# A change to a kernel

A Trainium2 kernel in raw Bass. Each change is traced through the code before it is run; then its result is given, and at the end why.

## The inputs

From the reference program:

~~~python
kernel_name = 'mk_seq_preln_d2_jaxref_r8_a732f0'
~~~

The reference program's inputs, by name, type and shape:

~~~text
L0_attn_resid_pre: float32 [2, 512, 256]
L0_attn_W_Q: float32 [16, 256, 128]
L0_attn_W_K: float32 [16, 256, 128]
L0_attn_W_V: float32 [16, 256, 128]
L0_attn_W_O: float32 [16, 128, 256]
L0_attn_b_Q: float32 [16, 128]
L0_attn_b_K: float32 [16, 128]
L0_attn_b_V: float32 [16, 128]
L0_attn_b_O: float32 [256]
L0_ffn_gate_weight: float32 [16, 256]
L0_ffn_expert_bias: float32 [16]
L0_ffn_gate_proj: float32 [16, 128, 256]
L0_ffn_up_proj: float32 [16, 128, 256]
L0_ffn_down_proj: float32 [16, 256, 128]
L0_ffn_shared_gate: float32 [128, 256]
L0_ffn_shared_up: float32 [128, 256]
L0_ffn_shared_down: float32 [256, 128]
L1_attn_q_w: float32 [256, 256]
L1_attn_k_w: float32 [256, 256]
L1_attn_v_w: float32 [256, 256]
L1_attn_q_b: float32 [256]
L1_attn_k_b: float32 [256]
L1_attn_v_b: float32 [256]
L1_attn_out_w: float32 [256, 256]
L1_attn_out_b: float32 [256]
L1_ffn_gate_w: float32 [16, 256]
L1_ffn_expert_bias: float32 [16]
L1_ffn_w_gate: float32 [16, 128, 256]
L1_ffn_w_up: float32 [16, 128, 256]
L1_ffn_w_down: float32 [16, 256, 128]
L1_ffn_sw_gate: float32 [128, 256]
L1_ffn_sw_up: float32 [128, 256]
L1_ffn_sw_down: float32 [256, 128]
~~~

## The kernel

This version passes the check below. Parts that the changes do not touch are left out, as marked.

~~~python
import itertools
from contextlib import ExitStack
import numpy as np
import concourse.bass as bass
from concourse import mybir
ALU = mybir.AluOpType
ACT = mybir.ActivationFunctionType
AX = mybir.AxisListType
F32 = mybir.dt.float32
F32R = mybir.dt.float32r
BF16 = mybir.dt.bfloat16
P = 128
B, S, D = 2, 512, 256
T = B * S
NT = T // P
QT = S // P
DC = D // P
# ... lines 18 to 22 left out
E, I = 16, 128
# ... lines 24 to 29 left out
H1, DH1 = 16, 16
# ... lines 31 to 43 left out
def build_program(nc, a, out):
    es = ExitStack()
    with es:
        sems = {}
        def sem(name):
            if name not in sems:
                sems[name] = es.enter_context(nc.semaphore(name))
            return sems[name]
        cursor = [(nc.sbuf_base + 31) // 32 * 32]
        def sb(name, shape, dt=F32):
            t = nc.alloc_sbuf_tensor_at(name, shape, dt, offset=cursor[0])
            size = int(np.prod(shape[1:])) * (2 if dt == BF16 else 4)
            cursor[0] += (size + 31) // 32 * 32
            return t
# ... lines 58 to 62 left out
        xT_lo = sb("xT_lo", [P, DC, T], F32R)
# ... lines 64 to 74 left out
        region = cursor[0]
# ... lines 76 to 79 left out
        wqk = [sb(f"wqk_{p}", [P, 2, DC, DH0], F32R) for p in ("hi", "lo")]
        wv_raw = sb("wv_raw", [P, DC, DH0])
        wv = [sb(f"wv_{p}", [P, 2, DC, 2, DH0], F32R) for p in ("hi", "lo")]
        wo_raw = sb("wo_raw", [P, D])
        wo = [sb(f"wo_{p}", [P, D], F32R) for p in ("hi", "lo")]
# ... lines 85 to 99 left out
        z0 = [sb(f"z0_{p}", [P, S], F32R) for p in ("hi", "lo")]
        l0_end = cursor[0]
        def ffn_large(r, f):
            r.ew = [sb(f"ew{f}_{p}", [P, EW_SLOTS, 3 * D], F32R) for p in ("hi", "lo")]
# ... lines 104 to 107 left out
            r.hid = [sb(f"hid{f}_{p}", [P, 2, S], F32R) for p in ("hi", "lo")]
        def ffn_small(r):
            r.gw = [sb(f"gw_{p}", [P, DC, E], F32R) for p in ("hi", "lo")]
# ... lines 111 to 129 left out
            r.wrec = sb("wrec", [P, QT])
            r.cw = sb("cw", [P, 2, QT, E])
            r.cwT = sb("cwT", [E, S])
            r.sexp = sb("sexp", [E, S])
# ... lines 134 to 147 stand in the diff
        ffn_large(ff[1], 1)
        assert cursor[0] <= early1_end
        cursor[0] = early1_end
        qs = sb("qs", [P, 6, S], F32R)
        ks = sb("ks", [P, 6, S], F32R)
        nm1 = sb("nm1", [P, 2, 4 * QT])
        nm_s = sb("nm_s", [P, 2, 8 * QT], F32R)
# ... lines 155 to 161 stand in the diff
        bv_rows = sb("bv_rows", [P, H0 * DH0])
# ... lines 163 to 168 stand in the diff
        zst = sb("zst", [P, 2, S])
        znT = sb("znT", [P, QT, 2, 4 * DH1])
        zc = sb("zc", [P, B * DC, S])
        e1 = sb("e1", [P, 2 * QT, S])
        assert cursor[0] <= late_end
        ps = es.enter_context(nc.psum_tensor("ps", [P, 8, BANK], F32))
        cw_dram = [nc.dram_tensor(f"cw_dram{k}", (E, T), F32).ap() for k in range(2)]
# ... lines 176 to 178 left out
        def wait(eng, name, value):
            if not known(value) or value > 0:
                eng.wait_ge(sem(name), value)
        def valid(n, count):
            return not known(n) or 0 <= n < count
        def ln_stats(dve, k, h):
# ... lines 185 to 195 left out
            dve.tensor_scalar(vareps[:, tiles.start:tiles.stop], meanvar[:, tiles.start:tiles.stop, 1], LN_EPS, None,
                              ALU.add).then_inc(sem("ln_var"), 1)
        def ln_xn(dve, k, h):
            dve.wait_ge(sem("ln_rstd"), 2 * k + h + 1)
            for t in range(h * QT, (h + 1) * QT):
                dve.tensor_scalar(xn[:, t, :], x[:, t, :], meanvar[:, t, 0:1], rstd[:, t:t + 1],
                                  ALU.subtract, ALU.mult).then_inc(sem("xn"), 1)
# ... lines 203 to 207 left out
        def ln_low(dve, k, h):
            for c in range(DC):
                g = DC * h + c
                dve.wait_ge(sem("xT_hi"), 2 * DC * k + g + 1)
                dve.tensor_tensor(xT_lo[:, c, h * S:(h + 1) * S], ps[:, ln_bank(k, h, c), :],
                                  fp(xT_hi[:, c, h * S:(h + 1) * S]), ALU.subtract).then_inc(sem("xT_lo"), 1)
# ... lines 214 to 221 left out
        def ln_pe(pe, k, halves=(0, 1)):
            if k == 0:
                pe.wait_ge(sem("ident"), 16)
            for h in halves:
                for c in range(DC):
                    pe.wait_ge(sem("xn"), k * NT + QT * (h + 1))
                    if (k, h) in RING_T:
                        bank_wait(pe, "xT", DC * (2 * k + h) + c)
# ... lines 230 to 240 left out
        SPOT = {3: (4, 0), 2: (3, 0), 0: (3, 3 * P), 1: (2, 0)}
        TSPOT = {0: (7, 0), 1: (3, P), 3: (3, 0), 2: (4, 2 * P)}
# ... lines 243 to 249 left out
        def a0_pe(pe, i):
# ... lines 251 to 261 left out
            if valid(i + 1, N0):
                n = i + 1
                wait(pe, "q_rot", 2 * n + 2)
                for qi in QORDER:
# ... lines 266 to 268 left out
                    bank, col = SPOT[qi]
# ... lines 270 to 285 left out
            if valid(i, N0):
# ... lines 287 to 289 left out
                for g, js in enumerate(TGROUP):
                    if g:
                        wait(pe, "sgn", of_tile(min(n + 2, N0) if known(n) else n + 2, (0, 3)[g - 1]))
                    for j in js:
                        bank, col = TSPOT[j]
# ... lines 295 to 324 left out
        def a0_act(act, i):
            if valid(i + 2, N0):
                n = i + 2
                for t in range(2):
                    wait(act, "q_ps", of_pair(n + 1, t))
                    wait(act, "q_sin", of_pair(n, t))
                    act.activation(q_in[:, t, :], ps[:, 5 + t, :], ACT.Identity,
                                   bias=bqkv0[:, t, bass.ds(n, 1)]).then_inc(sem("q_ev"), 1)
# ... lines 333 to 337 left out
            if valid(i + 1, N0):
                n = i + 1
                for qi in QORDER:
# ... lines 341 to 344 left out
                    bank, col = SPOT[qi]
# ... lines 346 to 349 left out
            if valid(i, N0):
                n = i
                wait(act, "pv", n)
                for g, js in enumerate(TGROUP):
                    wait(act, "wT_ps", of_group(n + 1, g))
                    for j in js:
                        bank, col = TSPOT[j]
# ... lines 357 to 366 left out
            if valid(i + 1, N0):
                n = i + 1
                for qi in QORDER:
                    wait(act, "nmax", of_tile(n + 1, qi))
                    wait(act, "w", of_tile(n, qi))
                    act.activation(ex[:, qi, ROW[qi]], sabs[:, qi, ROW[qi]], ACT.Exp,
                                   bias=nmax[:, qi:qi + 1]).then_inc(sem("ex"), 1)
# ... lines 374 to 386 left out
        def v_rows(dve, i):
            if valid(pair_head(i), N0):
                n = pair_head(i)
                col = (n % H0 if known(n) else n - batch[0] * H0) * DH0
# ... lines 391 to 394 left out
                dve.tensor_tensor(v0[:, slot_of(2 - odd()), 2 * odd():2 * odd() + 2, :],
                                  ps[:, 2, :].rearrange("p (t d) -> p t d", t=2),
                                  bv_rows[:, bass.ds(col, 2 * DH0)].unsqueeze(1).broadcast_to([P, 2, 2 * DH0]),
                                  ALU.add).then_inc(sem("v0"), 1)
        def a0_dve(dve, i):
            if valid(i + 2, N0):
                n = i + 2
                for t in range(2):
                    wait(dve, "q_ev", of_pair(n + 1, t))
                    dve.scalar_tensor_tensor(out=ps[:, 5 + t, :], in0=ps[:, 5 + t, :], scalar=bqkv0[:, t, bass.ds(n, 1)],
                                             in1=cos0[:, :], op0=ALU.add, op1=ALU.mult).then_inc(sem("q_cos"), 1)
                for t in range(2):
# ... lines 407 to 409 left out
                    dve.tensor_tensor(q_rot[:, par(2), t, :], ps[:, 5 + t, :], q_sin[:, t, :], ALU.add).then_inc(sem("q_rot"), 1)
# ... lines 411 to 425 left out
            if valid(i + 1, N0):
                n = i + 1
                wait(dve, "den", 4 * n + 4)
                dve.tensor_scalar(dene[:, :], den[:, :], 1e-6, None, ALU.add).then_inc(sem("dene"), 1)
# ... lines 430 to 435 left out
            if valid(i + 1, N0):
# ... lines 437 to 439 left out
                for qi in QORDER:
                    dve.scalar_tensor_tensor(out=w[:, qi, ROW[qi]], in0=ex[:, qi, ROW[qi]], scalar=rden[:, qi:qi + 1],
                                             in1=sgn[:, par(1), qi, ROW[qi]], op0=ALU.mult, op1=ALU.mult).then_inc(sem("w"), 1)
# ... lines 443 to 450 left out
        def a0_pool(pool, i):
# ... lines 452 to 455 left out
            if valid(i + 2, N0):
                n = i + 2
                for t in range(2):
                    wait(pool, f"swap{t}", 32 * (n + 1))
                    wait(pool, "q_rot", of_pair(n, t))
                    pool.tensor_tensor(q_sin[:, t, :], q_sw[:, t, :], sin0[:, :], ALU.mult).then_inc(sem("q_sin"), 1)
# ... lines 462 to 486 left out
        def a0_sp(sp, i):
# ... lines 488 to 493 left out
            if valid(i + 2, N0):
                n = i + 2
                for t in range(2):
                    wait(sp, "q_ev", of_pair(n + 1, t))
                    for o in range(2):
                        sp.dma_start(q_sw[o:P:2, t, :], q_in[1 - o:P:2, t, :]).then_inc(sem(f"swap{t}"), 16)
# ... lines 500 to 526 left out
        def a0_steps(eng, step, at=None, i=-4):
# ... lines 528 to 552 left out
        def a0_at_pool(pool, i):
            if i == -3:
                pool.wait_ge(sem("tab0"), 80)
            if H0 - 5 <= i < H0 - 1:
# ... lines 557 to 559 left out
                pool.tensor_tensor(x[:, t:t + 2, :], x[:, t:t + 2, :],
                                   bo_row[:, 0, :].unsqueeze(1).broadcast_to([P, 2, D]), ALU.add).then_inc(sem("x_bo0"), 1)
# ... lines 562 to 621 left out
                pe.wait_ge(sem("xT_lo"), 2 * DC)
# ... lines 623 to 782 left out
        def logits(pe, f, h):
            pe.wait_ge(sem("xT_lo"), DC * (2 * (2 * f + 1) + h + 1))
            if h == 0:
                wait_f(pe, f, "gw_lo", 1)
            if (f, h) == (1, 0):
                bank_wait(pe, "logits", 0)
# ... lines 789 to 793 left out
        def score_turn(pe, f, h):
            wait_f(pe, f, "score_e", h + 1)
            if (f, h) == (1, 0):
                bank_wait(pe, "scoreT", 0)
# ... lines 798 to 800 left out
        def cw_turn(pe, f, h):
# ... lines 802 to 804 left out
            if (f, h) == (1, 0):
                bank_wait(pe, "cwT", 0)
# ... lines 807 to 817 left out
        def cw_weighted(dve, i):
# ... lines 819 to 823 left out
            dve.tensor_tensor(ff[0].guw[:, i % 2, :], ff[0].gu[:, i % 2, :], ps[:, SPREAD_BANK[r], :], ALU.mult).then_inc(sem("guw"), 1)
        def gate(pe, f, i):
            m, h = ITEMS[i]
            pe.wait_ge(sem("xT_lo"), DC * (2 * (2 * f + 1) + h + 1))
# ... lines 828 to 846 left out
        def down(pe, f, i):
            m, h = ITEMS[i]
            wait_f(pe, f, "hid_lo", i + 1)
            if m == 0:
                wait_f(pe, f, "score_rd", h + 1)
                wait_f(pe, f, "cwT", h + 1 if (f, h) != (0, 0) else 0)
                if (f, h) == (1, 0):
                    pe.wait_ge(sem("znT"), QUADS - 1)
# ... lines 855 to 910 left out
        def silu_done(eng, f, n):
            if n > TANH_ITEMS[f]:
                wait_f(eng, f, "silu", n - TANH_ITEMS[f])
            elif n > 0:
                eng.wait_ge(sem("gate_half"), TANH_ITEMS[0] * f + n)
        def silu_by_tanh(dve, f, i):
            half = ff[f].gu[:, i % 2, :]
            dve.wait_ge(sem("tanh"), TANH_ITEMS[0] * f + i + 1)
            dve.scalar_tensor_tensor(out=half, in0=half, scalar=1.0, in1=ps[:, gu_pair(f, i)[0], :],
                                     op0=ALU.add, op1=ALU.mult).then_inc(sem("gate_half"), 1)
# ... lines 921 to 929 left out
        def ew_high(eng, f, i):
            wait_f(eng, f, f"ew_ld{i % RAW_SLOTS}", 16 * (i // RAW_SLOTS + 1))
            wait_f(eng, f, "y", i + 1 - EW_SLOTS)
# ... lines 933 to 972 left out
        def weighted(pool, f, i):
# ... lines 974 to 979 left out
            pool.tensor_tensor(ff[f].guw[:, i % 2, :], ff[f].gu[:, i % 2, :], ff[f].cwb[:, r % CWB_SLOTS, :],
                               ALU.mult).then_inc(sem("guw"), 1)
# ... lines 982 to 997 left out
        def gated(dve, f, i):
# ... lines 999 to 1002 left out
            dst = ff[f].gu
            if ITEMS[i][0] == 0:
                wait_f(dve, f, "hid_lo", i - 1)
                dst = ff[f].guw
            if i < TANH_ITEMS[f]:
                dve.scalar_tensor_tensor(out=dst[:, i % 2, :], in0=ff[f].gu[:, i % 2, :], scalar=0.5, in1=ps[:, gu_pair(f, i)[1], :],
                                         op0=ALU.mult, op1=ALU.mult).then_inc(sem("gu"), 1)
            else:
                dve.tensor_tensor(dst[:, i % 2, :], ff[f].gu[:, i % 2, :], ps[:, gu_pair(f, i)[1], :], ALU.mult).then_inc(sem("gu"), 1)
# ... lines 1012 to 1015 left out
        def y_to_x(dve, f, h):
            wait_f(dve, f, "y", M * (h + 1))
            for k in range(2):
                t = QT * h + 2 * k
                dve.tensor_tensor(x[:, t:t + 2, :], x[:, t:t + 2, :],
                                  ps[:, Y_BANK[f, h][k], :].rearrange("p (t d) -> p t d", t=2), ALU.add).then_inc(sem("x_add"), 1)
# ... lines 1022 to 1056 left out
        def ffn_route(dve, f):
# ... lines 1058 to 1078 left out
            for h in range(2):
# ... lines 1080 to 1082 left out
                dve.tensor_scalar(r.onep[:, :, :], ps[:, SCORET_BANK[f, h], 0:QT * E].rearrange("p (t e) -> p t e", t=QT),
                                  1.0, None, ALU.add).then_inc(sem("score_rd"), 1)
# ... lines 1085 to 1139 left out
                dve.scalar_tensor_tensor(out=r.cw[:, h, :, :], in0=r.chosen[:, :, :], scalar=ROUTE_SCALE[f],
                                         in1=r.wrec[:, :].unsqueeze(2).broadcast_to([P, QT, E]),
                                         op0=ALU.mult, op1=ALU.mult).then_inc(sem("cw"), 1)
                yield
        GROUPS1 = [(t, mt, h) for h in range(2) for mt in range(DC) for t in range(2)]
        QUADS = N1 // 2
        HEADS = 4
        TILES = QUADS * HEADS * QT
        STEPS = QUADS * QT
        SLOTS = 6
        LEAD = 7
        WARM_MAX = range(26, 32)
        LOW_DVE = 4
        S_BANKS = 3
        S_BANK = (3, 0, 1)
        PV_BANK = 2
# ... lines 1156 to 1172 stand in the diff
        STEP_LN, STEP_T0, STEP_LOGIT = 21, 24, 25
        STEP_SPLIT = {21: 0, 22: 1, 23: 2, 27: 3, 28: 4}
        STEP_ITEM = {26: 0, 27: 1, 29: 2, 30: 3, 31: 4}
        STEP_CWT = 28
        TAIL_ZT, TAIL_ZC, TAIL_Y = 5, 6, 7
        def tile_at(n):
            quad, r = divmod(n, HEADS * QT)
# ... lines 1180 to 1194 left out
        def bank_order():
            order = []
            def step(k, j):
                if has_tile(k):
                    order.append(("max", HEADS * (k + LEAD) + j))
                if taken_at(k, j) is not None:
                    order.append(("taken", taken_at(k, j)))
                if zT_at(k, j) is not None:
                    order.append(("zT", zT_at(k, j)))
# ... lines 1204 to 1210 stand in the diff
                for j in range(2):
                    if i in ROW_LEAD:
# ... lines 1213 to 1219 stand in the diff
                    if i in ROW_LEAD:
                        step(ROW_LEAD[i], j)
            rows = len(order)
            for k in range(STEPS):
                for j in range(HEADS):
                    step(k, j)
                order.extend(("y", t) for t in STEP_Y.get(k, ()))
# ... lines 1227 to 1236 left out
            for place, entry in enumerate(order):
                if entry in LATE_BANK:
                    banks[entry] = LATE_BANK[entry]
                    continue
                if place == rows:
                    n = 0
                banks[entry] = (ROW_RING if place < rows else STEP_RING)[n % 4]
# ... lines 1244 to 1250 stand in the diff
            same = [entry for entry in ORDER[:place] if BANK_OF[entry] == BANK_OF[kind, n]]
            if same:
# ... lines 1253 to 1261 stand in the diff
            for part in range(2):
                if part == 0:
                    sp.wait_ge(sem("qk1_hi"), g + 1)
                elif g < LOW_DVE:
                    sp.wait_ge(sem("qk1_lo_dve"), g + 1)
                else:
                    sp.wait_ge(sem("qk1_lo_pool"), g - LOW_DVE + 1)
# ... lines 1269 to 1274 stand in the diff
        def maxima(sp, quad):
            sp.wait_ge(sem("nmT"), quad + 1)
            for pair in range(2):
                for part in range(2):
                    sp.dma_start(fp(qs[ROWS_S + part:P:STK, (2 * quad + pair) % SLOTS, :]),
                                 fp(nmT[part * 16 + pair * 8:part * 16 + pair * 8 + 8, quad % 2, :])
                                 ).then_inc(sem(f"nm_st{quad % 2}"), 16)
        def a1_row_sp(sp, i):
            if i in ONES_AT:
                ones_sp(sp, *ONES_AT[i])
            if i in W1_LOAD_AT:
                part = W1_LOAD_AT[i]
                sp.wait_ge(sem("x_add"), 4)
                sp.dma_start(w1_raw[:, part, :, :], a["w1"][:, part]).then_inc(sem(f"w1_ld{part // 2}"), 16)
            if i == TAB1_AT:
                for dst, name in ((cos1, "cos1"), (sin1, "sin1")):
# ... lines 1291 to 1303 stand in the diff
            sp.wait_ge(sem("st_ps"), HEADS * QT * (quad + 1))
            for n in range(2 * quad + SLOTS, 2 * quad + SLOTS + 2):
                load(sp, n)
        def a1_sp(sp):
# ... lines 1308 to 1322 stand in the diff
            maxima(sp, 5)
# ... lines 1324 to 1351 stand in the diff
            slot, rows = head_rows(quad, j, ROWS_S)
            if n % 8 == 0:
                pe.wait_ge(sem(f"stage_ld{slot}"), 32 * ((2 * quad + j // 2) // SLOTS + 1))
            bank_wait(pe, "max", n)
            if n in WARM_MAX:
                warm(pe, 2, BANK_OF["max", n], xT_hi[:, 0, :])
            pe.matmul(ps[:, BANK_OF["max", n], :], qs[rows, slot, qi * P:(qi + 1) * P], ks[rows, slot, :],
                      start=True, stop=True).then_inc(sem("s1"), 1)
        def taken_pe(pe, quad):
            pe.wait_ge(sem("nm_lo"), quad + 1)
            bank_wait(pe, "taken", quad)
            pe.transpose(ps[0:2 * HEADS * QT, BANK_OF["taken", quad], 0:P], fp(nm_s[:, quad % 2, :]), ident[:, :]
                         ).then_inc(sem("nmT_ps"), 1)
        def zT_pe(pe, quad):
            pe.wait_ge(sem("zst"), quad + 1)
            if quad < QUADS - 1:
                bank_wait(pe, "zT", quad)
            bank = BANK_OF["zT", quad] if quad < QUADS - 1 else ZT_TAIL
            for i in range(QT):
                last = pe.transpose(ps[:, bank, i * P:(i + 1) * P], zst[:, quad % 2, i * P:(i + 1) * P], ident[:, :])
            last.then_inc(sem("zT"), 1)
        def zc_pe(pe, ch):
            pe.wait_ge(sem("znT"), 2 * ch + 2)
            if ch < B * DC - 1:
                bank_wait(pe, "zc", ch)
            bank = BANK_OF["zc", ch] if ch < B * DC - 1 else ZC_TAIL
# ... lines 1378 to 1380 left out
        def slot_pe(pe, k, j):
            if has_tile(k):
                maximum_pe(pe, HEADS * (k + LEAD) + j)
            if taken_at(k, j) is not None:
                taken_pe(pe, taken_at(k, j))
            if zT_at(k, j) is not None:
                zT_pe(pe, zT_at(k, j))
# ... lines 1388 to 1400 stand in the diff
                for j in (0, 1) if part == 0 else (2, 3):
# ... lines 1402 to 1408 stand in the diff
            quad, kt = divmod(s, QT)
            if s == 0 and j == 0:
                pe.wait_ge(sem("max"), HEADS * LEAD)
            if kt == 0 and j == 0:
                pe.wait_ge(sem("vx_one"), quad // QT + 1)
                wait(pe, "zst", quad)
                pe.wait_ge(sem("v1"), quad // QT * 2 + 2)
            pe.wait_ge(sem("e1"), HEADS * s + j + 1)
            pe.matmul(ps[2 * DH1 * j:2 * DH1 * (j + 1), PV_BANK, :], vx[quad // QT][:, kt, HEADS * (quad % QT) + j, :],
                      e1[:, s % 2 * HEADS + j, :], start=kt == 0, stop=kt == QT - 1, skip_group_check=True).then_inc(sem("pv1"), 1)
# ... lines 1419 to 1421 left out
        def a1_tail_pe(pe, i):
            if i == TAIL_ZT:
                pe.wait_ge(sem("e1"), HEADS * STEPS)
# ... lines 1425 to 1427 left out
            if i == TAIL_Y:
                pe.wait_ge(sem("zc"), B * DC)
                for t in range(QT):
                    y_pe(pe, QT + t, t // 2, t % 2 * D)
        def a1_pe(pe):
            def scores(n):
# ... lines 1434 to 1438 left out
                if n == 0:
                    pe.wait_ge(sem("max"), HEADS * (LEAD - 1) + 1)
# ... lines 1441 to 1447 left out
            for s in range(STEPS):
# ... lines 1449 to 1461 left out
                        gate(pe, 1, item)
                    if item is not None and j == 2:
                        up(pe, 1, item)
# ... lines 1465 to 1471 stand in the diff
                    ln_pe(pe, 2, (1,))
                if s == STEP_T0:
                    ln_pe(pe, 3, (0,))
                if s == STEP_CWT:
# ... lines 1476 to 1481 stand in the diff
            if g == 4:
                act.wait_ge(sem("stk_st"), 16 * 3 * 4)
            act.activation(qk1[0][:, t, mt, :], rr[:, g % 2, :], ACT.Copy).then_inc(sem("qk1_hi"), 1)
        def take(act, quad):
            act.wait_ge(sem("nmT_ps"), quad + 1)
            wait(act, f"nm_st{quad % 2}", 64 * (quad // 2))
            act.activation(nmT[:, quad % 2, :], ps[0:2 * HEADS * QT, BANK_OF["taken", quad], 0:P], ACT.Copy).then_inc(sem("nmT"), 1)
        def chunk(act, ch):
            act.wait_ge(sem("zcT"), ch + 1)
            act.activation(zc[:, ch, :], ps[:, BANK_OF["zc", ch] if ch < B * DC - 1 else ZC_TAIL, :], ACT.Copy).then_inc(sem("zc"), 1)
        def read_out(act, quad):
            act.wait_ge(sem("pv1"), HEADS * QT * (quad + 1))
            wait(act, "zT", quad - 1)
            act.activation(zst[:, quad % 2, :], ps[:, PV_BANK, :], ACT.Copy).then_inc(sem("zst"), 1)
        def w1_high(act, part):
            act.wait_ge(sem(f"w1_ld{part // 2}"), 32)
            act.activation(w1[0][:, part, :, :], w1_raw[:, part, :, :], ACT.Copy).then_inc(sem("w1_hi"), 1)
        def w1_low(dve, part):
            dve.wait_ge(sem("w1_hi"), part + 1)
            dve.tensor_tensor(w1[1][:, part, :, :], w1_raw[:, part, :, :], fp(w1[0][:, part, :, :]),
                              ALU.subtract).then_inc(sem("w1_lo"), 1)
        def a1_row_act(act, i):
            if i in W1_AT:
                w1_high(act, W1_AT[i])
            if i == ROW_T:
# ... lines 1507 to 1512 stand in the diff
            if i == TAIL_ZC:
                chunk(act, B * DC - 1)
        def a1_act(act):
            for s in range(STEPS):
                for j in range(HEADS):
                    n = HEADS * s + j
                    act.wait_ge(sem("st_ps"), n + 1)
                    wait(act, "pv1", HEADS * (s - 2) + j + 1)
                    act.activation(e1[:, s % 2 * HEADS + j, :], ps[:, S_BANK[n % S_BANKS], :], ACT.Exp, scale=SCALE1).then_inc(sem("e1"), 1)
                    if j == 1 and s % QT == 0 and s > 0:
                        read_out(act, s // QT - 1)
                if taken_at(s, TAKEN_AT) is not None:
# ... lines 1525 to 1530 stand in the diff
                    ln_act(act, 2, (1,))
                if s == STEP_T0:
                    ln_act(act, 3, (0,))
# ... lines 1534 to 1547 left out
                if s in STEP_SPLIT:
                    if STEP_SPLIT[s] == 0:
                        act.wait_ge(sem("v1"), 4)
                    ew_high_act(act, 1, STEP_SPLIT[s])
        def low(eng, g):
            t, mt, h = GROUPS1[g]
# ... lines 1554 to 1567 stand in the diff
                               bo_row[:, 1, :].unsqueeze(1).broadcast_to([P, QT, D]), ALU.add).then_inc(sem("x_bo"), 1)
        def a1_row_pool(pool, i):
            if i == ROW_ONE:
# ... lines 1571 to 1578 stand in the diff
            ln_pool(pool, 2, (1,))
# ... lines 1580 to 1587 stand in the diff
            ln_xn(pool, 3, 0)
            gw_low(pool, 1)
            for i in range(3):
                ew_low(pool, 1, i)
            for i in range(3, 5):
                ew_low(pool, 1, i)
            for i in range(1, 5):
# ... lines 1595 to 1610 stand in the diff
                              ps[:, BANK_OF["v", v], :].rearrange("p (t h d) -> p t h d", t=2, h=H1),
                              bv1[:, :].rearrange("p (h d) -> p h d", h=H1).unsqueeze(1).broadcast_to([P, 2, H1, DH1]),
                              ALU.add).then_inc(sem("v1"), 1)
        def maximum_dve(dve, n):
            quad, j, qi = tile_at(n)
            col = j * QT + qi
            dve.wait_ge(sem("s1"), n + 1)
            dve.tensor_reduce(nm1[:, quad % 2, col:col + 1], ps[:, BANK_OF["max", n], :], AX.X, ALU.max,
# ... lines 1619 to 1626 left out
        def normal(dve, quad):
            zt = ps[:, BANK_OF["zT", quad] if quad < QUADS - 1 else ZT_TAIL, :].rearrange("p (i j d) -> p i j d", i=QT, j=HEADS)
            dve.wait_ge(sem("zT"), quad + 1)
            dve.reciprocal(rd[:, :, :], zt[:, :, :, DH1]).then_inc(sem("rd"), 1)
            dve.wait_ge(sem("rd"), quad + 1)
            wait(dve, "zcT", quad // 2)
            dve.tensor_tensor(znT[:, :, quad % 2, :].rearrange("p i (j d) -> p i j d", j=HEADS), zt[:, :, :, 0:DH1],
                              rd[:, :, :].unsqueeze(3).broadcast_to([P, QT, HEADS, DH1]), ALU.mult).then_inc(sem("znT"), 1)
        def slot_dve(dve, k, j):
            if has_tile(k):
                maximum_dve(dve, HEADS * (k + LEAD) + j)
# ... lines 1638 to 1652 stand in the diff
                    low(dve, ROW_HIGH[i])
                if i in W1_AT:
                    w1_low(dve, W1_AT[i])
            if i in ROW_LEAD:
                for j in (0, 1) if part == 0 else (2, 3):
                    slot_dve(dve, ROW_LEAD[i], j)
        def a1_tail_dve(dve, i):
# ... lines 1660 to 1663 left out
            if i == TAIL_Y:
                for k in range(2):
# ... lines 1666 to 1668 left out
                    dve.tensor_tensor(x[:, t:t + 2, :], x[:, t:t + 2, :],
                                      ps[:, k, :].rearrange("p (t d) -> p t d", t=2), ALU.add).then_inc(sem("x_add"), 1)
        def a1_dve(dve):
            def y_add(t, bank):
                dve.wait_ge(sem("y1"), t + 1)
                dve.tensor_tensor(x[:, t, :], x[:, t, :], ps[:, bank, 0:D], ALU.add).then_inc(sem("y_add"), 1)
                if t % 2 == 1:
                    dve.wait_ge(sem("y_add"), t + 1)
# ... lines 1677 to 1709 left out
        def _(sp):
# ... lines 1711 to 1719 left out
            for dst, name in ((cos0, "cos0"), (sin0, "sin0")):
                sp.dma_start(dst[:, :], a[name]).then_inc(sem("tab0"), 16)
# ... lines 1722 to 1733 left out
        def _(pe):
# ... lines 1735 to 1741 left out
            pe.wait_ge(sem("xT_lo"), DC)
# ... lines 1743 to 1770 left out
def _rope_tables():
    pos = np.arange(S, dtype=np.float32)
    inv0 = (1.0 / np.float32(10000.0) ** (np.arange(0, DH0, 2, dtype=np.float32) / np.float32(DH0))).astype(np.float32)
    f0 = (pos[None, :] * inv0[:, None]).astype(np.float32)
    cos0, sin0 = np.repeat(np.cos(f0), 2, 0), np.repeat(np.sin(f0), 2, 0)
# ... lines 1776 to 1783 stand in the diff
        return m.reshape(-1, P, m.shape[-1]).transpose(1, 0, 2)
    i = {k: np.asarray(v) for k, v in i.items()}
    d = {"x": i["L0_attn_resid_pre"].reshape(T, D), "ident": np.eye(P, dtype=np.float32)}
    d["cos0"], d["sin0"], d["cos1"], d["sin1"] = _rope_tables()
    def heads(wt):
        return wt.reshape(H0, DC, P, DH0).transpose(0, 2, 1, 3)
    d["wqk0"] = np.stack([heads(i["L0_attn_W_Q"]), heads(i["L0_attn_W_K"])], axis=2)
    d["wv0"] = heads(i["L0_attn_W_V"])
    d["wo0"] = i["L0_attn_W_O"].reshape(H0, DH0, D)
    bias = np.stack([i["L0_attn_b_Q"], i["L0_attn_b_K"], i["L0_attn_b_V"]])
    d["bqkv0"] = np.tile(bias.transpose(2, 0, 1), (1, 1, B))
    d["bo0"] = i["L0_attn_b_O"].reshape(DC, P).T
    lower = np.arange(GROUPS)[None, :] < np.arange(GROUPS)[:, None]
    d["lower4"] = lower.astype(np.float32).reshape(-1)
    names = (("gate_weight", "expert_bias", "gate_proj", "up_proj", "down_proj", "shared_gate", "shared_up", "shared_down"),
             ("gate_w", "expert_bias", "w_gate", "w_up", "w_down", "sw_gate", "sw_up", "sw_down"))
    for f in range(2):
        gate_w, ebias, g, u, dn, sg, su, sd = (i[f"L{f}_ffn_{n}"] for n in names[f])
        d[f"gw{f}"] = chunks(gate_w.T)
        d[f"ebias{f}"] = ebias
# ... lines 1804 to 1814 stand in the diff
def kernel(**inputs):
    import concourse.bacc as bacc
    from concourse.bass_utils import run_bass_kernel_spmd
# ... lines 1818 to 1820 left out
    out = nc.dram_tensor("out", (T, D), F32, kind="ExternalOutput").ap()
# ... lines 1822 to 1824 left out
~~~

## The check

Each version is built for the chip and then run in the instruction-level simulator with its race detector on. The run must end, and the outputs must be finite and agree with the reference within bounds. A version can fail by a data race, a semaphore race, a deadlock, NaN or inf, wrong values, a read of memory that it has not written, or a refusal by the build. The simulator fills memory that was never written with NaN and refuses most reads of bytes that still belong to an earlier tile. The race detector takes semaphore waits and drains, with what follows from them, as order. Queue order serves between TensorE's matmuls and transposes, except in the row-tile case below; on another engine it does not order a compute instruction's write after an earlier compute instruction's read, whatever the distance. It also counts as data races, when nothing orders them, two engines on one PSUM bank and 32-partition quadrant, reads included; two matmuls from different row tiles of one tiling mode into one bank and quadrant; and two Pool instructions in which different Q7 cores both read or both write the same 16 partitions, the cores being counted from each operand's start partition. A wait on an engine's compute instruction covers its earlier compute instructions. Most reads of SBUF or PSUM bytes last written under another tensor's name are refused, padding included.

## Change 1, to the kernel above

~~~diff
--- before.py
+++ after.py
@@ -134,14 +134,14 @@
         ff = [Tiles(), Tiles()]
         small = Tiles()
         cursor[0] = region
-        w1_raw = sb("w1_raw", [P, 6, DC, D])
+        w1_raw = sb("w1_raw", [P, 4, DC, D])
         early1 = cursor[0]
-        w1 = [sb(f"w1_{p}", [P, 5, DC, D], F32R) for p in ("hi", "lo")]
+        w1 = [sb(f"w1_{p}", [P, 3, DC, D], F32R) for p in ("hi", "lo")]
         cos1 = sb("cos1", [P, S])
         sin1 = sb("sin1", [P, S])
-        b1 = sb("b1", [P, 4, DC])
+        b1 = sb("b1", [P, 2, DC])
         bv1 = sb("bv1", [P, D])
-        rc, rs, rr = (sb(f"{name}", [P, 2, S]) for name in ("rc", "rs", "rr"))
+        qe, qw, rc, rs, rr = (sb(f"{name}", [P, 2, S]) for name in ("qe", "qw", "rc", "rs", "rr"))
         qk1 = [sb(f"qk1_{p}", [P, 2, DC, S], F32R) for p in ("hi", "lo")]
         early1_end = cursor[0]
         cursor[0] = early1
@@ -155,7 +155,7 @@
         nmT = sb("nmT", [8 * QT, 2, P], F32R)
         rd = sb("rd", [P, QT, 4])
         vx = [sb("vx_0", [P, QT, H1, 2 * DH1])]
-        late = cursor[0]
+        late = cursor[0] = max(cursor[0], l0_end)
         ffn_large(ff[0], 0)
         late_end = cursor[0]
         cursor[0] = ff[0].hid_at
@@ -163,6 +163,7 @@
         assert cursor[0] <= late_end and late >= l0_end
         cursor[0] = late_end
         ffn_small(small)
+        print("MEM", region, l0_end, late, late_end, cursor[0], nc.sbuf_usable_end)
         assert cursor[0] <= nc.sbuf_usable_end
         cursor[0] = late
         vx.append(sb("vx_1", [P, QT, H1, 2 * DH1]))
@@ -1156,17 +1157,16 @@
         TAKEN_AT, ZT_AT, ZC_AT = 1, 1, 2
         ZT_TAIL, ZC_TAIL = 2, 3
         ROW_STATS, ROW_T = 19, 20
-        ROW_GROUP = {21: ((0, 0), (0, 1)), 22: ((1, 0), (1, 1)), 23: ((2, 0), (2, 1)), 24: ((3, 0),), 25: ((3, 1),)}
+        ROW_GROUP = {21: 0, 22: 1, 23: 2, 24: 3}
         ROW_V = {25: 0, 26: 1}
-        ROW_HIGH = {22: 0, 23: 1, 24: 2, 26: 3}
+        ROW_HIGH = {22: 0, 23: 1, 24: 2, 25: 3}
         ROW_LEAD = {27: -7, 28: -6, 29: -5, 30: -4, 31: -3, 32: -2, NI: -1}
-        ROW_STACK = {23: 0, 24: 1, 26: 2, 27: 3}
-        ROW_LOADS = {25: (0, 4), 29: (4, SLOTS)}
+        ROW_STACK = {23: 0, 24: 1, 25: 2, 26: 3}
+        ROW_LOADS = {25: (0, 4), 28: (4, SLOTS)}
         ROW_BO, ROW_ONE = 27, 8
         STEP_T1 = 3
-        STEP_GROUP = {(4, 1): (4, 0), (4, 3): (4, 1), (5, 1): (5, 0), (5, 3): (5, 1), (7, 2): (6, 0), (8, 2): (6, 1),
-                      (9, 3): (7, 0), (10, 3): (7, 1)}
-        STEP_HIGH = {5: 4, 6: 5, 9: 6, 11: 7}
+        STEP_GROUP = {(4, 1): 4, (5, 1): 5, (7, 2): 6, (8, 2): 7}
+        STEP_HIGH = {6: 4, 7: 5, 9: 6, 10: 7}
         STEP_V = {(12, 2): 2, (13, 2): 3}
         STEP_BO = 6
         STEP_Y = {19: (0, 1), 20: (2, 3)}
@@ -1204,7 +1204,7 @@
                 if zc_at(k, j) is not None:
                     order.append(("zc", zc_at(k, j)))
                 if (k, j) in STEP_GROUP:
-                    order.append(("qk", 2 * STEP_GROUP[k, j][0] + STEP_GROUP[k, j][1]))
+                    order.append(("qk", STEP_GROUP[k, j]))
                 if (k, j) in STEP_V:
                     order.append(("v", STEP_V[k, j]))
             for i in range(ROW_T, NI + 1):
@@ -1213,7 +1213,8 @@
                         step(ROW_LEAD[i], j)
                 if i == ROW_T:
                     order.extend(("xT", 2 * DC * 2 + c) for c in range(DC))
-                order.extend(("qk", 2 * g + sw) for g, sw in ROW_GROUP.get(i, ()))
+                if i in ROW_GROUP:
+                    order.append(("qk", ROW_GROUP[i]))
                 if i in ROW_V:
                     order.append(("v", ROW_V[i]))
                 for j in range(2, HEADS):
@@ -1244,7 +1245,7 @@
                 n += 1
             return order, banks
         ORDER, BANK_OF = bank_order()
-        DONE_BY = {"max": "max", "taken": "nmT", "zT": "znT", "zc": "zc", "qk": "rs", "v": "v1", "y": "y_add", "xT": "xT_lo",
+        DONE_BY = {"max": "max", "taken": "nmT", "zT": "znT", "zc": "zc", "qk": "qk1_cos", "v": "v1", "y": "y_add", "xT": "xT_lo",
                    "logits": "score_e", "scoreT": "score_rd", "cwT": "cwT"}
         def bank_wait(eng, kind, n):
             place = ORDER.index((kind, n))
@@ -1253,9 +1254,9 @@
                 kind, n = same[-1]
                 eng.wait_ge(sem(DONE_BY[kind]), n + 1 + (2 if kind in ("logits", "scoreT", "cwT") else 0))
         ONES_AT = {4: (0, 0), 5: (0, 1), 6: (1, 0), 7: (1, 1)}
-        W1_LOAD_AT = {7 + part: part for part in range(6)}
+        W1_LOAD_AT = {7 + part: part for part in range(4)}
         TAB1_AT = 14
-        W1_AT = {11 + 2 * part: part for part in range(5)}
+        W1_AT = {11 + 2 * part: part for part in range(3)}
         def stack(sp, g):
             t, mt, h = GROUPS1[g]
             rows = stk_dram[t].rearrange("(b h r) s -> b h r s", b=B, r=STK)[h, mt * H1 // 2:(mt + 1) * H1 // 2]
@@ -1269,6 +1270,11 @@
                 for j in range(3):
                     if PARTS[j][t] == part:
                         sp.dma_start(rows[:, j * DH1:(j + 1) * DH1, :], fp(qk1[part][:, t, mt, :])).then_inc(sem("stk_st"), 16)
+        def swap_halves(sp, g):
+            sp.wait_ge(sem("qk1_ev"), g + 1)
+            wait(sp, "rs", g - 1)
+            for o in range(2):
+                sp.dma_start(qw[o:P:2, g % 2, :], qe[1 - o:P:2, g % 2, :]).then_inc(sem(f"qk1_sw{g % 2}"), 16)
         def load(sp, n):
             for t, dst in enumerate((qs, ks)):
                 sp.dma_start(fp(dst[:, n % SLOTS, :]), stk_dram[t][n * P:(n + 1) * P, :]).then_inc(sem(f"stage_ld{n % SLOTS}"), 16)
@@ -1291,13 +1297,15 @@
                     sp.dma_start(dst[:, :], a[name]).then_inc(sem("tab1"), 16)
                 sp.dma_start(b1[:, :, :], a["b1"]).then_inc(sem("tab1"), 16)
                 sp.dma_start(bv1[:, :], a["bv1"].partition_broadcast(P)).then_inc(sem("tab1"), 16)
-            if i in ROW_STACK:
-                stack(sp, ROW_STACK[i])
             if i in ROW_LOADS:
                 sp.wait_ge(sem("stk_st"), 16 * 3 * (2 if ROW_LOADS[i][0] == 0 else 4))
                 sp.wait_ge(sem("ones_st"), 16 * 8)
                 for n in range(*ROW_LOADS[i]):
                     load(sp, n)
+            if i in ROW_STACK:
+                stack(sp, ROW_STACK[i])
+            if i in ROW_GROUP:
+                swap_halves(sp, ROW_GROUP[i])
             if i == NI - 1:
                 maxima(sp, 0)
         def loads_after(sp, quad):
@@ -1308,15 +1316,19 @@
             ffn_sp(sp, 1)
             maxima(sp, 1)
             loads_after(sp, 0)
+            swap_halves(sp, 4)
+            swap_halves(sp, 5)
             maxima(sp, 2)
             stack(sp, 4)
             stack(sp, 5)
             sp.wait_ge(sem("stk_st"), 16 * 3 * 6)
+            swap_halves(sp, 6)
             loads_after(sp, 1)
+            swap_halves(sp, 7)
             maxima(sp, 3)
             stack(sp, 6)
+            stack(sp, 7)
             loads_after(sp, 2)
-            stack(sp, 7)
             maxima(sp, 4)
             sp.wait_ge(sem("stk_st"), 16 * 3 * 8)
             loads_after(sp, 3)
@@ -1324,28 +1336,27 @@
             loads_after(sp, 4)
             maxima(sp, 6)
             maxima(sp, 7)
-        def group_pe(pe, g, sw):
+        def group_pe(pe, g):
             t, mt, h = GROUPS1[g]
-            bank_wait(pe, "qk", 2 * g + sw)
-            if sw == 0:
-                pe.wait_ge(sem("xT_lo"), 2 * DC * 2 + DC * (h + 1))
-                pe.wait_ge(sem("w1_lo"), 2 * t + 2)
+            bank_wait(pe, "qk", g)
+            pe.wait_ge(sem("xT_lo"), 2 * DC * 2 + DC * (h + 1))
+            pe.wait_ge(sem("w1_lo"), t + 1)
             if g == 0:
                 wait_f(pe, 0, "gu", PAIR_UNTIL)
             for j in range(3 * DC):
                 ch, (pw, px) = j // 3, PARTS[j % 3]
-                last = pe.matmul(ps[:, BANK_OF["qk", 2 * g + sw], :], w1[pw][:, 2 * t + sw, ch, mt * P:(mt + 1) * P],
+                last = pe.matmul(ps[:, BANK_OF["qk", g], :], w1[pw][:, t, ch, mt * P:(mt + 1) * P],
                                  half_of((xT_hi, xT_lo)[px][:, ch, :], h), start=j == 0, stop=j == 3 * DC - 1)
             last.then_inc(sem("qk1_ps"), 1)
         def v_pe(pe, v):
             bank_wait(pe, "v", v)
-            pe.wait_ge(sem("w1_lo"), 5)
+            pe.wait_ge(sem("w1_lo"), 3)
             for t2 in range(2):
                 t = 2 * v + t2
                 for j in range(3 * DC):
                     ch, (pw, px) = j // 3, PARTS[j % 3]
                     last = pe.matmul(ps[:, BANK_OF["v", v], t2 * D:(t2 + 1) * D], (xT_hi, xT_lo)[px][:, ch, t * P:(t + 1) * P],
-                                     w1[pw][:, 4, ch, :], start=j == 0, stop=j == 3 * DC - 1)
+                                     w1[pw][:, 2, ch, :], start=j == 0, stop=j == 3 * DC - 1)
             last.then_inc(sem("v1_ps"), 1)
         def maximum_pe(pe, n):
             quad, j, qi = tile_at(n)
@@ -1388,13 +1399,13 @@
             if zc_at(k, j) is not None:
                 zc_pe(pe, zc_at(k, j))
             if (k, j) in STEP_GROUP:
-                group_pe(pe, *STEP_GROUP[k, j])
+                group_pe(pe, STEP_GROUP[k, j])
             if (k, j) in STEP_V:
                 v_pe(pe, STEP_V[k, j])
         def a1_row_pe(pe, i, part):
             if part == 1:
-                for g, sw in ROW_GROUP.get(i, ()):
-                    group_pe(pe, g, sw)
+                if i in ROW_GROUP:
+                    group_pe(pe, ROW_GROUP[i])
                 if i in ROW_V:
                     v_pe(pe, ROW_V[i])
             if i in ROW_LEAD:
@@ -1402,7 +1413,7 @@
                     slot_pe(pe, ROW_LEAD[i], j)
         def y_pe(pe, t, bank, col):
             for ch in range(DC):
-                last = pe.matmul(ps[:, bank, col:col + D], zc[:, t // QT * DC + ch, t % QT * P:(t % QT + 1) * P], w1_raw[:, 5, ch, :],
+                last = pe.matmul(ps[:, bank, col:col + D], zc[:, t // QT * DC + ch, t % QT * P:(t % QT + 1) * P], w1_raw[:, 3, ch, :],
                                  start=ch == 0 and col == 0, stop=ch == DC - 1, skip_group_check=True)
             last.then_inc(sem("y1"), 1)
         def pv_pe(pe, s, j):
@@ -1465,7 +1476,7 @@
                 for n, t in enumerate(STEP_Y.get(s, ())):
                     if t == 0:
                         pe.wait_ge(sem("zc"), DC)
-                        pe.wait_ge(sem("w1_ld2"), 32)
+                        pe.wait_ge(sem("w1_ld1"), 32)
                     bank_wait(pe, "y", t)
                     y_pe(pe, t, BANK_OF["y", t], 0)
                 if s == STEP_T1:
@@ -1476,6 +1487,14 @@
                     cw_turn(pe, 1, 0)
                 if item in (3, 4):
                     down(pe, 1, item - 3)
+        def evict(act, g):
+            t, mt, h = GROUPS1[g]
+            act.wait_ge(sem("qk1_ps"), g + 1)
+            if g == 0:
+                act.wait_ge(sem("tab1"), 16 * 4)
+            wait(act, f"qk1_sw{g % 2}", 32 * (g // 2))
+            act.activation(qe[:, g % 2, :], ps[:, BANK_OF["qk", g], :], ACT.Identity,
+                           bias=b1[:, t, mt:mt + 1]).then_inc(sem("qk1_ev"), 1)
         def high(act, g):
             t, mt, h = GROUPS1[g]
             act.wait_ge(sem("rr"), g + 1)
@@ -1507,6 +1526,8 @@
                 ln_act(act, 2, (0,))
             if i in ROW_HIGH:
                 high(act, ROW_HIGH[i])
+            if i in ROW_GROUP:
+                evict(act, ROW_GROUP[i])
             if i in ROW_LEAD and taken_at(ROW_LEAD[i], TAKEN_AT) is not None:
                 take(act, taken_at(ROW_LEAD[i], TAKEN_AT))
         def a1_tail_act(act, i):
@@ -1525,6 +1546,9 @@
                     take(act, taken_at(s, TAKEN_AT))
                 if zc_at(s, ZC_AT) is not None:
                     chunk(act, zc_at(s, ZC_AT))
+                for j in range(HEADS):
+                    if (s, j) in STEP_GROUP:
+                        evict(act, STEP_GROUP[s, j])
                 if s in STEP_HIGH:
                     high(act, STEP_HIGH[s])
                 if s == STEP_T1:
@@ -1554,14 +1578,19 @@
             eng.wait_ge(sem("qk1_hi"), g + 1)
             eng.tensor_tensor(qk1[1][:, t, mt, :], rr[:, g % 2, :], fp(qk1[0][:, t, mt, :]),
                               ALU.subtract).then_inc(sem("qk1_lo_dve" if g < LOW_DVE else "qk1_lo_pool"), 1)
-        def rotated(pool, g):
-            pool.wait_ge(sem("rs"), 2 * (g + 1))
-            wait(pool, "qk1_hi", g - 1)
+        def turned(pool, g):
+            pool.wait_ge(sem(f"qk1_sw{g % 2}"), 32 * (g // 2 + 1))
+            wait(pool, "rr", g - 1)
+            pool.tensor_tensor(rs[:, g % 2, :], qw[:, g % 2, :], sin1[:, :], ALU.mult).then_inc(sem("rs"), 1)
+        def rotated(eng, g):
+            eng.wait_ge(sem("rs"), g + 1)
+            eng.wait_ge(sem("qk1_cos"), g + 1)
+            wait(eng, "qk1_hi", g - 1)
             if g - 2 < LOW_DVE:
-                wait(pool, "qk1_lo_dve", g - 1)
+                wait(eng, "qk1_lo_dve", g - 1)
             else:
-                wait(pool, "qk1_lo_pool", g - 1 - LOW_DVE)
-            pool.tensor_tensor(rr[:, g % 2, :], rc[:, g % 2, :], rs[:, g % 2, :], ALU.add).then_inc(sem("rr"), 1)
+                wait(eng, "qk1_lo_pool", g - 1 - LOW_DVE)
+            eng.tensor_tensor(rr[:, g % 2, :], rc[:, g % 2, :], rs[:, g % 2, :], ALU.add).then_inc(sem("rr"), 1)
         def x_bias(pool, h):
             pool.wait_ge(sem("xn"), 2 * NT + QT * (h + 1))
             pool.tensor_tensor(x[:, h * QT:(h + 1) * QT, :], x[:, h * QT:(h + 1) * QT, :],
@@ -1571,8 +1600,8 @@
                 for h in range(B):
                     if h == 0:
                         pool.memset(vx[h][:, :, :, DH1:2 * DH1], 1.0).then_inc(sem("vx_one"), 1)
-            if i in ROW_GROUP and ROW_GROUP[i][-1][1] == 1:
-                rotated(pool, ROW_GROUP[i][-1][0])
+            if i in ROW_GROUP:
+                turned(pool, ROW_GROUP[i])
             if i == ROW_BO:
                 x_bias(pool, 0)
         def a1_pool(pool):
@@ -1580,8 +1609,11 @@
             ln_xn(pool, 2, 1)
             pool.memset(vx[1][:, :, :, DH1:2 * DH1], 1.0).then_inc(sem("vx_one"), 1)
             for g in range(4, 8):
+                turned(pool, g)
                 rotated(pool, g)
-                low(pool, g)
+                if g % 2 == 1:
+                    low(pool, g - 1)
+                    low(pool, g)
                 if g == 5:
                     x_bias(pool, 1)
             ln_pool(pool, 3, (0,))
@@ -1595,16 +1627,13 @@
                 weighted(pool, 1, i)
                 if i in (2, 4):
                     ew_low(pool, 1, 4 + i // 2)
-        def group_dve(dve, g, sw):
+        def group_dve(dve, g):
             t, mt, h = GROUPS1[g]
-            dst, table = ((rc, cos1), (rs, sin1))[sw]
-            dve.wait_ge(sem("qk1_ps"), 2 * g + sw + 1)
+            dve.wait_ge(sem("qk1_ev"), g + 1)
             wait(dve, "rr", g - 1)
-            if (g, sw) == (0, 0):
-                dve.wait_ge(sem("tab1"), 16 * 4)
-            dve.scalar_tensor_tensor(out=dst[:, g % 2, :], in0=ps[:, BANK_OF["qk", 2 * g + sw], :],
-                                     scalar=b1[:, 2 * t + sw, mt:mt + 1], in1=table[:, :],
-                                     op0=ALU.add, op1=ALU.mult).then_inc(sem("rs"), 1)
+            dve.scalar_tensor_tensor(out=rc[:, g % 2, :], in0=ps[:, BANK_OF["qk", g], :],
+                                     scalar=b1[:, t, mt:mt + 1], in1=cos1[:, :],
+                                     op0=ALU.add, op1=ALU.mult).then_inc(sem("qk1_cos"), 1)
         def v_dve(dve, v):
             dve.wait_ge(sem("v1_ps"), v + 1)
             dve.tensor_tensor(vx[v // 2][:, v % 2 * 2:v % 2 * 2 + 2, :, 0:DH1],
@@ -1638,15 +1667,17 @@
             if zT_at(k, j) is not None:
                 normal(dve, zT_at(k, j))
             if (k, j) in STEP_GROUP:
-                group_dve(dve, *STEP_GROUP[k, j])
+                group_dve(dve, STEP_GROUP[k, j])
             if (k, j) in STEP_V:
                 v_dve(dve, STEP_V[k, j])
         def a1_row_dve(dve, i, part):
             if part == 0 and i == ROW_T:
                 ln_xn(dve, 2, 0)
             if part == 1:
-                for g, sw in ROW_GROUP.get(i, ()):
-                    group_dve(dve, g, sw)
+                if i in ROW_HIGH:
+                    rotated(dve, ROW_HIGH[i])
+                if i in ROW_GROUP:
+                    group_dve(dve, ROW_GROUP[i])
                 if i in ROW_V:
                     v_dve(dve, ROW_V[i])
                 if i in ROW_HIGH:
@@ -1776,8 +1807,8 @@
     sin0[0::2] *= -1.0
     inv1 = (1.0 / np.float32(10000.0) ** (np.arange(0, DH1, 2, dtype=np.float32) / np.float32(DH1))).astype(np.float32)
     f1 = (pos[None, :] * inv1[:, None]).astype(np.float32)
-    cos1 = np.tile(np.concatenate([np.cos(f1), np.cos(f1)]), (P // DH1, 1))
-    sin1 = np.tile(np.concatenate([-np.sin(f1), np.sin(f1)]), (P // DH1, 1))
+    cos1, sin1 = (np.tile(np.repeat(v, 2, 0), (P // DH1, 1)) for v in (np.cos(f1), np.sin(f1)))
+    sin1[0::2] *= -1.0
     return cos0, sin0, cos1, sin1
 def _layout(i):
     def chunks(m):
@@ -1804,11 +1835,12 @@
         every = [(sg, su, sd)] + [(g[e], u[e], dn[e]) for e in range(E)]
         d[f"ew{f}"] = np.stack([np.concatenate([chunks(g_.T).reshape(P, D), chunks(u_.T).reshape(P, D), dn_.T], axis=1)
                                 for g_, u_, dn_ in every])
-    swap = (np.arange(D) // DH1) * DH1 + (np.arange(D) + DH1 // 2) % DH1
+    place = np.arange(D)
+    pairs = place // DH1 * DH1 + place % 2 * (DH1 // 2) + place % DH1 // 2
     q, k = i["L1_attn_q_w"], i["L1_attn_k_w"]
-    d["w1"] = np.stack([chunks(m.T) for m in (q, q[swap], k, k[swap], i["L1_attn_v_w"], i["L1_attn_out_w"])], axis=1)
+    d["w1"] = np.stack([chunks(m.T) for m in (q[pairs], k[pairs], i["L1_attn_v_w"], i["L1_attn_out_w"])], axis=1)
     qb, kb = i["L1_attn_q_b"], i["L1_attn_k_b"]
-    d["b1"] = np.stack([v.reshape(DC, P).T for v in (qb, qb[swap], kb, kb[swap])], axis=1)
+    d["b1"] = np.stack([v.reshape(DC, P).T for v in (qb[pairs], kb[pairs])], axis=1)
     d["bv1"] = i["L1_attn_v_b"]
     d["bo1"] = i["L1_attn_out_b"].reshape(DC, P).T
     return {k: np.ascontiguousarray(v) for k, v in d.items()}
~~~

### Trace

1. Hunks in order.
- `w1_raw` goes from 6 to 4 parts, `w1` from 5 to 3, and `b1` from 4 to 2. `qe` and `qw` [P,2,S] are new.
- `late` becomes `max(cursor, l0_end)`, and a print is added.
- Row and step tables hold one entry per group. Ring entries `("qk", g)` are freed by `qk1_cos`.
- W1 loads run in rows 7..10 and splits in rows 11, 13, 15.
- New `swap_halves` on SP uses `qk1_sw0` and `qk1_sw1`. SP order changes in rows and steps.
- `group_pe` runs once per group, and v uses part 2. Out-projection uses raw part 3 under `w1_ld1`.
- New `evict` on ACT increments `qk1_ev`, new `turned` on Pool increments `rs`, and `rotated` runs on DVE for g<4 and on Pool for g>=4.
- Host side: q and k columns are paired, and tables and stacks change to match.

2. Space. Before: 12288 (`w1_raw`) + 20480 (`w1`) + 4096 + 32 + 1024 + 12288 + 16384 = 66592 bytes. After: 8192 + 12288 + 4096 + 32 + 1024 + 20480 + 16384 = 62496. The span from `early1` to `early1_end`, where `ff[1]` must fit, is 54304 both times, so that assert holds. The cursor is 4096 lower, and the `max` keeps `late >= l0_end`. `late_end` and the end of `small` cannot rise.

3. Do the moved buffers race with `ff[1]`? Offsets of `rc`, `rs`, `rr`, `qk1` from `early1` are unchanged (`rc` at 25632). `cos1`, `sin1`, `b1`, `bv1` move down, and `qe`/`qw` take 17440..25632. ACT's first `ew_high_act` (step 21) waits `v1` 4, which covers DVE readers. `sin1` is now read by Pool. `high(7)` at step 10 waits `rr` 8, a Pool increment after `turned(7)`, and that in turn waited for swap 7. All new readers are ordered.

4. Data. `pairs`: position 2i takes column i and 2i+1 takes i+8 of each 16-wide head. `cos1` repeats each frequency twice, and `sin1[0::2]` is negated. `qw[o:P:2] = qe[1-o:P:2]`, so even rows get x0·cos − x1·sin and odd rows x1·cos + x0·sin, the same rotation as before in permuted order. q and k share the permutation, so scores do not change. `w1` is [P,4,DC,D] and `b1` [P,2,DC], matching the tiles. Indices t = 0, 1 select q and k, 2 is v, 3 is out.

5. Weight waits. Parts 0,1 increment `w1_ld0` and parts 2,3 `w1_ld1`, each 32 when both are done; `w1_high(2)` waits `w1_ld1` 32. `group_pe` waits `w1_lo` t+1, and `v_pe` waits 3. `y_pe` waits `w1_ld1` 32. All match.

6. PSUM. ACT reads bank g after `qk1_ps` g+1. DVE reads it after `qk1_ev` g+1, so the two reads never meet. The next writer waits `qk1_cos` g+1 through `DONE_BY`, which follows both. Is the fixed hand-over to score banks (3,0,1) and PV bank 2 disturbed? For banks 3 and 2 it waits on `max` counts, hence on ring phase. Row entries drop from 8 qk to 4, a change of 4 in a ring of 4, so v and all `max` tiles keep their banks. Step entries also drop by 4, and by (10,3) the phase is the old one; between, `bank_wait` follows `ORDER`. The PE order in `a1_row_pe` and `slot_pe` matches that list.

7. Swap semaphores. Swap g adds 32 to `qk1_sw{g%2}`. `evict(2)` waits `qk1_sw0` 32, and swap 2 needs `qk1_ev` 3, so no later increment can fill that wait. `turned(g)` waits 32*(g//2+1), the full total. `qe` is rewritten only after its swap landed; `qw` only after `rs` g-1, that is `turned(g-2)`. The Trainium skill's warning about two DMAs in flight sharing a semaphore is met, since both DMAs of a swap are awaited together.

8. `rr` has two incrementing engines: DVE 1..4, Pool 5..8. Pool's `rotated(4)` waits `qk1_cos` 5, from DVE `group_dve(4)`, which is after `rotated(3)` on DVE. So increment 5 follows 4. `rs` comes from Pool only. Rewriting `rr[0]` for g=2 waits hi 1 and `qk1_lo_dve` 1; for g=6, hi 5 and `qk1_lo_pool` 1. `rc` and `rs` rewrites wait `rr` g-1. Same-engine reads after writes have waits: `rotated` waits both `rs` and `qk1_cos`.

9. Row trips. Row 21: PE group 0, ACT evict 0 (after `tab1` 64), SP swap 0, Pool turned 0, DVE cos 0. Row 22: DVE `rotated(0)` gives `rr` 1, ACT `high(0)` then `evict(1)`, DVE cos 1, then `low(0)`. No cycle. Row 25: SP waits `stk_st` 96 with only stacks 0,1 issued, since the loads now precede `stack(2)`, so the count is exact. Row 28 waits 192 after stacks 0..3. Loads 0..3 use heads of mt 0 (groups 0,1), and 4,5 use groups 2,3.

10. Step trips. DVE at (4,1) blocks for `qk1_ev` 5, given after ACT's step 4 exponentials. Can PE still issue those scores? Slots (4,2) and (4,3) reuse banks of entries DVE has finished before its group. The same holds at (7,2), (8,2), and at (5,1) for slot (5,2): the first entry over qk6 is (8,2). SP: swap 4 (step 4), swap 5 and `maxima(2)` (step 5), `stack(4)` needs `qk1_lo_pool` 1, which follows `rotated(5)` on Pool; swap 5 was issued earlier. Swap 6 needs `qk1_ev` 7, given in step 7 before `high(5)`. Loads 8,9 need groups 4,5 (`stk_st` 288) and are wanted at k=9.

11. Last trip. `turned(7)` needs swap 7, issued before `stack(6)`; `low(6)` and `low(7)` follow, with hi 7 at step 9 and hi 8 at step 10. `stack(7)` precedes `loads_after(2)` (st_ps 48, step 11; tiles wanted at k=13). `stk_st` 384 is exact. `high(4)` waits 192 before overwriting `qk1`.

12. Operands. Pool touches SBUF only; the ACT bias is an SBUF column; DVE takes one PSUM tensor. The stride-2 partition DMA has the form layer 0 uses. `sin1` reaches Pool through `tab1`, `qk1_ev` and `qk1_sw`, in order.

13. One thing remains open. In rows 22..25 ACT now waits on DVE's same-row `rotated`, and DVE on ACT's same-row `evict`. The place of these calls among layer 0's silu and gating work is left out, as is SP's lead on expert loads. `low` and `w1_low` already make DVE part 1 wait on same-row ACT work, but the reverse wait is new.

14. Weighing. No fault appears in the printed lines. The riskiest new access is ACT's PSUM read in `evict` beside the DVE read, closed by `dve.wait_ge(sem("qk1_ev"), g + 1)` and `qk1_cos` in `DONE_BY`. The residual risk is a row-level deadlock in unprinted order. The forecast is a pass.

Verdict before the run: it passes the check (chance of passing: 80 in 100).

### Result

The version passed the check.

## Why change 1 passed

A near version failed with a semaphore race:

~~~text
SemaphoreRace: SP (I-829) waits for semaphore $135 stk_st >= 96, which can be met by SP (I-798) (incremented it to 16), SP (I-799) (incremented it to 32), SP (I-801) (incremented it to 48), SP (I-811) (incremented it to 64), SP (I-812) (incremented it to 80), SP (I-814) (incremented it to 96) and also by SP (I-811) (incremented it to 64), SP (I-812) (incremented it to 80), SP (I-814) (incremented it to 96), SP (I-824) (incremented it to 112), SP (I-825) (incremented it to 128), SP (I-827) (incremented it to 144): on hardware the wait may pass after either.
~~~

From that version to this one:

~~~diff
--- before.py
+++ after.py
@@ -1163,5 +1163,5 @@
         ROW_LEAD = {27: -7, 28: -6, 29: -5, 30: -4, 31: -3, 32: -2, NI: -1}
         ROW_STACK = {23: 0, 24: 1, 25: 2, 26: 3}
-        ROW_LOADS = {25: (0, 4), 29: (4, SLOTS)}
+        ROW_LOADS = {25: (0, 4), 28: (4, SLOTS)}
         ROW_BO, ROW_ONE = 27, 8
         STEP_T1 = 3
@@ -1298,8 +1298,4 @@
                 sp.dma_start(b1[:, :, :], a["b1"]).then_inc(sem("tab1"), 16)
                 sp.dma_start(bv1[:, :], a["bv1"].partition_broadcast(P)).then_inc(sem("tab1"), 16)
-            if i in ROW_STACK:
-                stack(sp, ROW_STACK[i])
-            if i in ROW_GROUP:
-                swap_halves(sp, ROW_GROUP[i])
             if i in ROW_LOADS:
                 sp.wait_ge(sem("stk_st"), 16 * 3 * (2 if ROW_LOADS[i][0] == 0 else 4))
@@ -1307,4 +1303,8 @@
                 for n in range(*ROW_LOADS[i]):
                     load(sp, n)
+            if i in ROW_STACK:
+                stack(sp, ROW_STACK[i])
+            if i in ROW_GROUP:
+                swap_halves(sp, ROW_GROUP[i])
             if i == NI - 1:
                 maxima(sp, 0)
~~~

The weak point is row 25 on SP. `ROW_LOADS` there waits `stk_st` for 16 * 3 * 2 = 96, and `ROW_STACK` issues `stack(2)` in the same row. A stack adds 3 * 16 = 48. In this version the `if i in ROW_LOADS:` block stands before `stack(sp, ROW_STACK[i])`, so only stacks 0 and 1 can have counted, and 96 needs all of both.

In the near version the stack came first. 144 increments were then available to a wait for 96. The message names the two sets: I-798 to I-814, or I-811 to I-827, so the three DMAs of `stack(2)` (I-824, I-825, I-827) could stand in for I-798, I-799 and I-801. `load` could then read `stk_dram` rows not yet written. The kernel before the change was protected by having `stack(2)` in row 26.

The later waits are exact too: 192 in row 28 after stacks 0 to 3, 288 after stack 5, and 384 after stack 7. The deciding rule is the checker's, given by the message; the Trainium skill's DMA page supports it, saying that DMAs in flight on one semaphore can fill each other's count.

On a chip. No chip run of this version is shown, and a pass in the simulator leaves that open.

The trace in hindsight. The forecast was right. Step 9 decided it: it saw that the loads now precede `stack(2)` and that 96 is exact; step 11 did the same for 384. Step 13 is false for row 25 in "In rows 22..25 ACT now waits on DVE's same-row `rotated`, and DVE on ACT's same-row `evict`": `ROW_GROUP` ends at 24, so row 25 has no `evict`. The pass settles, for the simulator, step 13's doubt about a deadlock in the unprinted row order. Step 10's bank reuse rests on `taken_at` and related helpers, which are left out.

To carry over. When DMA batches that share one completion semaphore move to earlier rows, list every batch issued before each wait and check that the wait asks for exactly their total, or that every batch it does not count is ordered after the increments it counts; otherwise a smaller value can be met by a later batch.
